# A change to a kernel

A Trainium2 kernel in Tile for eight cores. Each change is traced through the code before it is run; then its result is given, and at the end why.

## The inputs

From the reference program:

~~~python
kernel_name = 'mk_xattn_ffn_d1_seqx_r4_8b2873'
~~~

The reference program's inputs, by name, type and shape, before any split over the cores:

~~~text
x: bfloat16 [32, 128, 256]
ctx_768: bfloat16 [32, 128, 192]
L0_xattn_Wq: bfloat16 [256, 256]
L0_xattn_bq: bfloat16 [256]
L0_xattn_Wk: bfloat16 [192, 256]
L0_xattn_bk: bfloat16 [256]
L0_xattn_Wv: bfloat16 [192, 256]
L0_xattn_bv: bfloat16 [256]
L0_xattn_Wo: bfloat16 [256, 256]
L0_xattn_bo: bfloat16 [256]
L0_ffn_clip_x: bfloat16 [1]
L0_ffn_clip_down: bfloat16 [1]
L0_ffn_w_gate: bfloat16 [704, 256]
L0_ffn_w_up: bfloat16 [704, 256]
L0_ffn_w_down: bfloat16 [256, 704]
~~~

## The kernel

This version passes the check below.

~~~python
import numpy as np
from concourse.libnrt import get_dma_mask_from_physical, logical_to_physical_core_id
import concourse.tile as tile
from concourse import bass, mybir
F32 = mybir.dt.float32
BF16 = mybir.dt.bfloat16
I8 = mybir.dt.int8
AF = mybir.ActivationFunctionType
OP = mybir.AluOpType
AX = mybir.AxisListType
ET = mybir.EngineType
GROUPS = [list(range(8))]
B, T, C, CK, H, D, I = 4, 128, 256, 192, 16, 16, 704
NT = B * T
IR = I // 8
HR = C // 8
ITILES = [(t, 128) for t in range(5)] + [(5, 64)]
MAGIC = 12582912.0
EPS = 1e-5
def input_shard_spec():
    ax = ("core_a", "core_b", "hbm")
    return {
        "x": (ax, None, None),
        "ctx_768": (ax, None, None),
        "L0_ffn_w_gate": (ax, None),
        "L0_ffn_w_up": (ax, None),
        "L0_ffn_w_down": (ax, None),
    }
def kernel(tc, ins, outs):
    nc = tc.nc
    out = outs[0]
    from contextlib import ExitStack
    V, A, P, PE = nc.vector, nc.scalar, nc.gpsimd, nc.tensor
    with ExitStack() as es:
        cst = es.enter_context(tc.sbuf_pool(name="cst", bufs=1))
        sb = es.enter_context(tc.sbuf_pool(name="sb", bufs=1))
        wk = es.enter_context(tc.sbuf_pool(name="wk", bufs=3))
        es.enter_context(tc.manual_schedule(engines={ET.PE, ET.Activation, ET.DVE, ET.Pool, ET.SP}))
        xt = [cst.tile([128, 2, C], BF16, name=f"xt{h}") for h in range(2)]
        ct = [cst.tile([128, 2, CK], BF16, name=f"ct{h}") for h in range(2)]
        wq = cst.tile([128, 2, C], BF16, name="wq")
        bq = cst.tile([1, C], BF16, name="bq")
        wk_ = cst.tile([97, 2, C], BF16, name="wk_")
        wv_ = cst.tile([97, 2, C], BF16, name="wv_")
        wo = cst.tile([128, 2, C], BF16, name="wo")
        bo = cst.tile([128, C], BF16, name="bo")
        clips = cst.tile([1, 2], BF16, name="clips")
        wgu = cst.tile([IR, 2, C], BF16, name="wgu")
        wd = cst.tile([HR, I], BF16, name="wd")
        V.memset(bo[:], 0.0)
        A.dma_start(out=ct[0][:], in_=ins["ctx_768"][0:2].rearrange("b q c -> q b c"))
        nc.sync.dma_start(out=xt[0][:], in_=ins["x"][0:2].rearrange("b q c -> q b c"))
        A.dma_start(out=wk_[0:96, :, :], in_=ins["L0_xattn_Wk"].rearrange("(t p) n -> p t n", p=96))
        nc.sync.dma_start(out=wk_[96:97, 1, :], in_=ins["L0_xattn_bk"][None, :])
        nc.sync.dma_start(out=wq[:], in_=ins["L0_xattn_Wq"].rearrange("(t p) n -> p t n", p=128))
        nc.sync.dma_start(out=bq[:], in_=ins["L0_xattn_bq"][None, :])
        nc.sync.dma_start(out=wv_[0:96, :, :], in_=ins["L0_xattn_Wv"].rearrange("(t p) n -> p t n", p=96))
        nc.sync.dma_start(out=wv_[96:97, 1, :], in_=ins["L0_xattn_bv"][None, :])
        nc.sync.dma_start(out=ct[1][:], in_=ins["ctx_768"][2:4].rearrange("b q c -> q b c"))
        nc.sync.dma_start(out=xt[1][:], in_=ins["x"][2:4].rearrange("b q c -> q b c"))
        nc.sync.dma_start(out=wo[:], in_=ins["L0_xattn_Wo"].rearrange("(t p) n -> p t n", p=128))
        nc.sync.dma_start(out=bo[0:1, :], in_=ins["L0_xattn_bo"][None, :])
        A.preload_act_table_set("natural_log_exp_and_others")
        ident = cst.tile([128, 128], BF16, name="ident")
        identf = cst.tile([128, 128], F32, name="identf")
        mask = cst.tile([128, 2], F32, name="mask")
        warm = cst.tile([128, 512], BF16, name="warm")
        eps_t = cst.tile([128, 1], F32, name="eps_t")
        ones_b = cst.tile([1, 256], BF16, name="ones_b")
        ones_k = cst.tile([128, 128], BF16, name="ones_k")
        cT = sb.tile([97, 2, NT], BF16, name="cT")
        Va = sb.tile([128, B, H, D + 1], BF16, name="Va")
        P.memset(ident[:], 0.0)
        P.affine_select(ident[:], ident[:], [[-1, 128]], OP.not_equal, 1.0, 0, 1)
        V.memset(warm[:], 0.0)
        V.memset(cT[96:97, :, :], 1.0)
        V.memset(eps_t[:], EPS)
        V.memset(ones_b[:], 1.0)
        P.memset(ones_k[:], 1.0)
        V.tensor_reduce(
            mask[:], ident[:].rearrange("p (g a e) -> p a g e", g=4, a=2), AX.XY, OP.add
        )
        P.memset(Va[:, :, :, D : D + 1], 1.0)
        P.dma_start(out=wgu[:, 0, :], in_=ins["L0_ffn_w_gate"][:, :])
        P.dma_start(out=wgu[:, 1, :], in_=ins["L0_ffn_w_up"][:, :])
        P.dma_start(out=wd[:], in_=ins["L0_ffn_w_down"][:, :])
        P.dma_start(out=clips[:, 0:1], in_=ins["L0_ffn_clip_x"][None, :])
        P.dma_start(out=clips[:, 1:2], in_=ins["L0_ffn_clip_down"][None, :])
        P.tensor_copy(identf[:], ident[:])
        xn = sb.tile([128, B, C], BF16, name="xn")
        xnT = sb.tile([128, 2, NT], BF16, name="xnT")
        QT = sb.tile([128, 2, NT], BF16, name="QT")
        Km = sb.tile([128, 2, 2, NT], BF16, name="Km")
        st1 = sb.tile([128, B, 6], F32, name="st1")
        mv1 = sb.tile([128, B, 2], F32, name="mv1")
        rs1 = sb.tile([128, B], F32, name="rs1")
        qb = sb.tile([128, 2], F32, name="qb")
        kraw = sb.tile([128, 2, 2 * T], BF16, name="kraw")
        def rstd_of(rs, mv):
            A.activation(rs, mv, AF.Ln, bias=eps_t[:])
            A.activation(rs, rs, AF.Exp, scale=-0.5)
        x1 = sb.tile([128, B, C], F32, name="x1")
        xn2 = sb.tile([128, B, C], F32, name="xn2")
        amx = sb.tile([128, B + 1], F32, name="amx")
        wdq = sb.tile([HR, I], BF16, name="wdq")
        msg = sb.tile([128, 4, IR], BF16, name="msg")
        msgd = sb.tile([128, 6, HR], BF16, name="msgd")
        ev = sb.tile([128, 4, 8, IR], BF16, name="ev")
        evd = sb.tile([128, 8, 6, HR], BF16, name="evd")
        P.memset(msgd[:], 0.0)
        krow = cst.tile([1, 2, 128], F32, name="krow")
        xq = sb.tile([128, 2, NT], BF16, name="xq")
        xq8 = sb.tile([128, 2, NT], I8, name="xq8")
        xTs = sb.tile([128, 2, 2 * T], F32, name="xTs")
        hT = sb.tile([128, 6, NT], BF16, name="hT")
        amh = sb.tile([128, 2, 6], F32, name="amh")
        V.memset(amh[:], 0.0)
        V.memset(hT[64:128, 5, :], 0.0)
        psA = es.enter_context(tc.psum_pool(name="psA", bufs=1))
        if True:
            def ps(shape, dt, name, tag, bufs):
                return psA.tile(shape, dt, name=name, tag=tag, bufs=bufs)
            misc = lambda shape, dt, name: ps(shape, dt, name, "misc", 3)
            def warm_up(n, w, cols=512):
                for _ in range(n):
                    PE.matmul(w[:, 0:cols], lhsT=warm[:, 0:128], rhs=warm[:, 0:cols], start=True, stop=True)
            def ctx_T(h):
                p = misc([96, 2, 2 * T], BF16, "cps")
                for bb in range(2):
                    for kt in range(2):
                        PE.transpose(p[:, kt, bb * T : (bb + 1) * T], ct[h][:, bb, kt * 96 : (kt + 1) * 96], ident[:])
                A.copy(cT[0:96, :, h * 256 : (h + 1) * 256], p[:])
            def k_mm(h, p, t):
                hs = slice(h * 256, (h + 1) * 256)
                cs = slice(t * 128, (t + 1) * 128)
                PE.matmul(p, lhsT=wk_[0:96, 0, cs], rhs=cT[0:96, 0, hs], start=True, stop=False)
                PE.matmul(p, lhsT=wk_[:, 1, cs], rhs=cT[:, 1, hs], start=False, stop=True)
            def k_evac(h, p, t, par, act):
                o = Km[:, t, par, h * 256 : (h + 1) * 256]
                if act:
                    A.activation(o, p, AF.Copy, scale=mask[:, par : par + 1])
                else:
                    V.tensor_scalar(o, p, mask[:, par : par + 1], None, OP.mult)
            def v_mm(h):
                p = misc([128, 2, C], F32, "vps")
                for bb in range(2):
                    ts = slice((2 * h + bb) * T, (2 * h + bb + 1) * T)
                    PE.matmul(p[:, bb, :], lhsT=cT[0:96, 0, ts], rhs=wv_[0:96, 0, :], start=True, stop=False)
                    PE.matmul(p[:, bb, :], lhsT=cT[:, 1, ts], rhs=wv_[:, 1, :], start=False, stop=True)
                A.copy(Va[:, 2 * h : 2 * h + 2, :, 0:D], p[:].rearrange("p b (h d) -> p b h d", d=D))
            def ln1_stats(h, bb):
                V.bn_stats(st1[:, 2 * h + bb, :], xt[h][:, bb, :])
                V.bn_aggr(mv1[:, 2 * h + bb, :], st1[:, 2 * h + bb, :])
            def ln1_rstd(h):
                rstd_of(rs1[:, 2 * h : 2 * h + 2], mv1[:, 2 * h : 2 * h + 2, 1])
            def x_T(h, p, kt):
                for bb in range(2):
                    PE.transpose(p[:, bb * T : (bb + 1) * T], xn[:, 2 * h + bb, kt * 128 : (kt + 1) * 128], ident[:])
            def q_bias():
                p = ps([128, 2], F32, "qbp", "S", 2)
                for t in range(2):
                    PE.matmul(p[:, t : t + 1], lhsT=bq[:, t * 128 : (t + 1) * 128], rhs=ones_b[:, 0:1], start=True, stop=True)
                V.tensor_scalar(qb[:], p[:], 0.25, None, OP.mult)
            def q_mm(h, p, t):
                hs = slice(h * 256, (h + 1) * 256)
                cs = slice(t * 128, (t + 1) * 128)
                for kt in range(2):
                    PE.matmul(p, lhsT=wq[:, kt, cs], rhs=xnT[:, kt, hs], start=kt == 0, stop=kt == 1)
            U = {}
            def rows(u):
                b, r = divmod(u, 4)
                return slice(b * T, (b + 1) * T), slice(32 * r, 32 * r + 32)
            def S_ST(us, ut):
                mms = [[], []]
                if us is not None:
                    U.setdefault(us, {})["S"] = S = ps([128, 4, T], F32, "S", "S", 2)
                    ts, rs_ = rows(us)
                    for t in range(2):
                        mms[0].append((S[:, 2 * t : 2 * t + 2, :], QT[rs_, t, ts], Km[rs_, t, :, ts], dict(start=True, stop=True)))
                if ut is not None:
                    U.setdefault(ut, {})["ST"] = ST = ps([128, 4, T], F32, "ST", "ST", 3)
                    ts, rs_ = rows(ut)
                    for j in range(4):
                        mms[1].append((
                            ST[:, j, :], Km[rs_, j // 2, j % 2, ts], QT[rs_, j // 2, ts],
                            dict(start=j == 0, stop=False, skip_group_check=True),
                        ))
                for t in range(2):
                    for o, l, r_, kw in mms[0][t : t + 1] + mms[1][2 * t : 2 * t + 2]:
                        PE.matmul(o, lhsT=l, rhs=r_, **kw)
            def S_max(u):
                m = wk.tile([128, 4], BF16, name="m", bufs=4)
                V.tensor_reduce(m[:], U[u]["S"][:], AX.X, OP.max, negate=True)
                U[u]["m"] = m
            def m_mm(u):
                ST, m = U[u]["ST"], U[u]["m"]
                for j in range(4):
                    PE.matmul(
                        ST[:, j, :], lhsT=m[:, j : j + 1].to_broadcast([128, 128]), rhs=ident[:],
                        start=False, stop=True, skip_group_check=True,
                    )
            def exp(u):
                PT = wk.tile([128, 4, T], BF16, name="PT", bufs=4)
                A.activation(PT[:], U[u]["ST"][:], AF.Exp)
                U[u]["PT"] = PT
            O, X = {}, {}
            def PV(u):
                b, r = divmod(u, 4)
                if r == 0:
                    O[b] = misc([128, H, D + 1], F32, "O")
                for j in range(4):
                    h = 8 * (j // 2) + 2 * r + (j % 2)
                    PE.matmul(O[b][:, h, :], lhsT=U[u]["PT"][:, j, :], rhs=Va[:, b, h, :], start=True, stop=True)
            def c1_rec(b):
                rec = wk.tile([128, H, 1], F32, name="rec")
                V.reciprocal(rec[:], O[b][:, :, D : D + 1])
                X.setdefault(b, {})["rec"] = rec
            def c1_mul(b):
                On = wk.tile([128, H, D], BF16, name="On")
                V.tensor_tensor(On[:], O[b][:, :, 0:D], X[b]["rec"][:].to_broadcast([128, H, D]), OP.mult)
                X[b]["On"] = On
            def c2(b):
                p = misc([128, 2, T], BF16, "oT_ps")
                oT = wk.tile([128, 2, T], BF16, name="oT")
                On = X[b]["On"][:].rearrange("p h d -> p (h d)")
                for t in range(2):
                    PE.transpose(p[:, t, :], On[:, t * 128 : (t + 1) * 128], ident[:])
                A.copy(oT[:], p[:])
                X[b]["oT"] = oT
            def c3a(b):
                xp = misc([128, C], F32, "xp")
                PE.matmul(xp[:], lhsT=ident[:], rhs=xt[b // 2][:, b % 2, :], start=True, stop=False)
                PE.matmul(xp[:], lhsT=ones_k[:], rhs=bo[:], start=False, stop=False)
                X.setdefault(b, {})["xp"] = xp
            def c3b(b):
                for t in range(2):
                    PE.matmul(X[b]["xp"][:], lhsT=X[b]["oT"][:, t, :], rhs=wo[:, t, :], start=False, stop=t == 1)
            def c4_stats(b):
                X[b]["st"] = wk.tile([128, 6], F32, name="st2")
                V.bn_stats(X[b]["st"][:], X[b]["xp"][:])
            def c4_aggr(b):
                X[b]["mv"] = wk.tile([128, 2], F32, name="mv2")
                V.bn_aggr(X[b]["mv"][:], X[b]["st"][:])
            def c4_copy(b):
                A.copy(x1[:, b, :], X[b]["xp"][:])
            def c4_rstd(b):
                rs2 = wk.tile([128, 1], F32, name="rs2")
                rstd_of(rs2[:], X[b]["mv"][:, 1:2])
                X[b]["rs"] = rs2
            def c4_nb(b):
                nb2 = wk.tile([128, 1], F32, name="nb2")
                V.tensor_scalar(nb2[:], X[b]["mv"][:, 0:1], -1.0, X[b]["rs"][:], OP.mult, OP.mult)
                X[b]["nb"] = nb2
            def c4_xn2(b):
                P.tensor_scalar(xn2[:, b, :], x1[:, b, :], X[b]["rs"][:], X[b]["nb"][:], OP.mult, OP.add)
            def c4_max(b):
                V.tensor_reduce(amx[:, b : b + 1], xn2[:, b, :], AX.X, OP.max, apply_absolute_value=True)
            W = {}
            am = wk.tile([IR, 3], F32, name="am_w", bufs=1)
            sc = wk.tile([IR, 3], F32, name="sc_w", bufs=1)
            inv = wk.tile([IR, 3], F32, name="inv_w", bufs=1)
            V.memset(am[:], 1.0)
            def w_absmax_gu():
                V.tensor_reduce(am[:, 0:2], wgu[:], AX.X, OP.max, apply_absolute_value=True)
            def w_absmax_d():
                V.tensor_reduce(am[0:HR, 2:3], wd[:], AX.X, OP.max, apply_absolute_value=True)
            def w_scale():
                V.tensor_scalar(sc[:], am[:], 1.0 / 127.0, None, OP.mult)
            def w_inv():
                V.reciprocal(inv[:], sc[:])
            gq = sb.tile([IR, 2, C], BF16, name="gq")
            def w_quant():
                for g in range(2):
                    tmp = wk.tile([IR, C], F32, name="tmp_gu", bufs=2)
                    P.tensor_scalar(tmp[:], wgu[:, g, :], inv[:, g : g + 1], MAGIC, OP.mult, OP.add)
                    P.tensor_scalar(gq[:, g, :], tmp[:], -MAGIC, sc[:, g : g + 1], OP.add, OP.mult)
                tmp = wk.tile([HR, I], F32, name="tmp_d", bufs=1)
                P.tensor_scalar(tmp[:], wd[:], inv[0:HR, 2:3], MAGIC, OP.mult, OP.add)
                P.tensor_scalar(wdq[:], tmp[:], -MAGIC, sc[0:HR, 2:3], OP.add, OP.mult)
            def w_T():
                p = misc([128, 4, IR], BF16, "wps")
                for g in range(2):
                    for kt in range(2):
                        PE.transpose(p[:, 2 * g + kt, :], gq[:, g, kt * 128 : (kt + 1) * 128], ident[0:IR, 0:IR])
                A.copy(msg[:], p[:])
                p = misc([128, 6, HR], BF16, "wpd")
                for t, n in ITILES:
                    PE.transpose(p[0:n, t, :], wdq[:, t * 128 : t * 128 + n], ident[0:HR, 0:HR])
                A.copy(msgd[:, 0:5, :], p[:, 0:5, :])
                A.copy(msgd[0:64, 5, :], p[0:64, 5, :])
            def w_send():
                with tc.collective(replica_groups=GROUPS, shared_outs=[ev[:], evd[:]], sems=2) as cc:
                    r0, r1 = cc.sems
                    inc = cc.remote_dma_broadcast_einops(ev[:], msg[:], remote_sem=r0, repeat="R p g f -> S p g R f")
                    incd = cc.remote_dma_broadcast_einops(evd[:], msgd[:], remote_sem=r1, repeat="R p t f -> S p R t f")
                    cc.wait_inc(r0, inc, acquire=[ev[:]])
                    cc.wait_inc(r1, incd, acquire=[evd[:]])
            wps = ps([128, 512], F32, "warmp", "ST", 3)
            warm_up(6, wps)
            cp = [misc([96, 2 * T], BF16, "cps") for _ in range(2)]
            for kt in range(2):
                for bb in range(2):
                    PE.transpose(cp[kt][:, bb * T : (bb + 1) * T], ct[0][:, bb, kt * 96 : (kt + 1) * 96], ident[:])
            warm_up(1, wps)
            ln1_stats(0, 0)
            ln1_stats(0, 1)
            ln1_rstd(0)
            A.copy(cT[0:96, 0, 0:256], cp[0][:])
            V.tensor_copy(cT[0:96, 1, 0:256], cp[1][:])
            for bb in range(2):
                V.tensor_scalar(xn[:, bb, :], xt[0][:, bb, :], mv1[:, bb, 0:1], rs1[:, bb : bb + 1], OP.subtract, OP.mult)
            kp = [ps([128, 2 * T], F32, "kps", "S", 2) for _ in range(2)]
            k_mm(0, kp[0][:], 0)
            k_mm(0, kp[1][:], 1)
            for par in range(2):
                k_evac(0, kp[0][:], 0, par, True)
            xp_ = [misc([128, 2 * T], BF16, "xps") for _ in range(2)]
            x_T(0, xp_[0], 0)
            x_T(0, xp_[1], 1)
            V.tensor_copy(xnT[:, 0, 0:256], xp_[0][:])
            A.copy(xnT[:, 1, 0:256], xp_[1][:])
            qp = [misc([128, 2 * T], F32, "qps"), ps([128, 2 * T], F32, "qps2", "S", 2)]
            warm_up(1, wps)
            q_bias()
            for par in range(2):
                k_evac(0, kp[1][:], 1, par, False)
            for t in range(2):
                q_mm(0, qp[t][:], t)
            A.activation(QT[:, 0, 0:256], qp[0][:], AF.Identity, bias=qb[:, 0:1], scale=0.25)
            V.tensor_scalar(QT[:, 1, 0:256], qp[1][:], 0.25, qb[:, 1:2], OP.mult, OP.add)
            v_mm(0)
            def bn1(b):
                V.bn_stats(st1[:, b, :], xt[b // 2][:, b % 2, :])
            def ag1(b):
                V.bn_aggr(mv1[:, b, :], st1[:, b, :])
            def xn1(b):
                V.tensor_scalar(xn[:, b, :], xt[b // 2][:, b % 2, :], mv1[:, b, 0:1], rs1[:, b : b + 1], OP.subtract, OP.mult)
            kinv = cst.tile([1, 2], F32, name="kinv")
            def k0():
                A.activation(kinv[:], clips[:], AF.Exp, scale=-1.0)
            def k1():
                V.tensor_scalar(kinv[:], kinv[:], 127.0, 127.0, OP.mult, OP.add)
            def k2():
                V.reciprocal(kinv[:], kinv[:])
            def k3():
                V.tensor_copy(krow[:], kinv[:].unsqueeze(2).to_broadcast([1, 2, 128]))
            def run(tab, u):
                for f, *args in tab.get(u, []):
                    f(*args)
            def k_half1():
                p = misc([128, 2, 2 * T], F32, "kps1")
                for t in range(2):
                    k_mm(1, p[:, t, :], t)
                A.copy(kraw[:], p[:])
                for par in range(2):
                    P.tensor_scalar(Km[:, :, par, 256:512], kraw[:], mask[:, par : par + 1], None, OP.mult)
            def x_half1():
                p = misc([128, 2, 2 * T], BF16, "xps1")
                for kt in range(2):
                    x_T(1, p[:, kt, :], kt)
                A.copy(xnT[:, :, 256:512], p[:])
            def q_half1():
                p = misc([128, 2, 2 * T], F32, "qps1")
                for t in range(2):
                    q_mm(1, p[:, t, :], t)
                for t in range(2):
                    A.activation(QT[:, t, 256:512], p[:, t, :], AF.Identity, bias=qb[:, t : t + 1], scale=0.25)
            WORK = {
                0: [(ctx_T, 1), (bn1, 2), (bn1, 3)],
                1: [(k_half1,), (ag1, 2), (ag1, 3), (ln1_rstd, 1)],
                2: [(xn1, 2), (xn1, 3)],
                3: [(x_half1,), (w_absmax_gu,)],
                4: [(q_half1,), (w_absmax_d,), (k0,)],
                5: [(v_mm, 1), (c1_rec, 0), (w_scale,), (c1_mul, 0)],
                6: [(c2, 0), (c3a, 0), (w_inv,), (w_quant,), (k1,)],
                7: [(c3b, 0), (k2,)],
                8: [(c4_stats, 0), (c4_copy, 0), (k3,)],
                9: [(c1_rec, 1), (c4_aggr, 0), (c1_mul, 1), (c4_rstd, 0)],
                10: [(c2, 1), (c3a, 1)],
                11: [(c3b, 1), (c4_nb, 0), (c4_xn2, 0), (w_T,), (w_send,)],
                12: [(c4_stats, 1), (c4_copy, 1)],
                13: [(c1_rec, 2), (c4_aggr, 1), (c1_mul, 2), (c4_rstd, 1), (c4_max, 0)],
                14: [(c2, 2), (c3a, 2)],
                15: [(c3b, 2), (c4_nb, 1), (c4_xn2, 1)],
            }
            S_ST(0, 0)
            S_ST(1, None)
            S_max(0)
            for u in range(16):
                if u < 15:
                    S_max(u + 1)
                    S_ST(u + 2 if u < 14 else None, u + 1)
                m_mm(u)
                exp(u)
                if u and u < 15:
                    PV(u - 1)
                run(WORK, u)
            PV(14)
            b = 3
            c3a(b)
            PV(15)
            xT = [ps([128, 2, 2 * T], F32, "xT", "ST", 3) for _ in range(2)]
            def xn2_T(b):
                for t in range(2):
                    PE.transpose(xT[b // 2][:, t, (b % 2) * T : (b % 2 + 1) * T], xn2[:, b, t * 128 : (t + 1) * 128], identf[:])
            def c4_xn2_act(b):
                A.activation(xn2[:, b, :], X[b]["xp"][:], AF.Identity, bias=X[b]["nb"][:], scale=X[b]["rs"][:])
            wps = ps([128, 512], F32, "warmp", "S", 2)
            c1_rec(b)
            c1_mul(b)
            c4_stats(2)
            c4_aggr(2)
            xn2_T(0)
            warm_up(2, wps)
            c2(b)
            c4_rstd(2)
            c4_copy(2)
            c4_nb(2)
            c4_xn2_act(2)
            warm_up(1, wps)
            c3b(b)
            warm_up(5, wps)
            xn2_T(1)
            c4_stats(b)
            c4_max(1)
            c4_aggr(b)
            mm = wk.tile([128, 2], F32, name="mm", bufs=1)
            c4_rstd(b)
            V.tensor_reduce(mm[:, 0:1], X[b]["xp"][:], AX.X, OP.max)
            V.tensor_reduce(mm[:, 1:2], X[b]["xp"][:], AX.X, OP.min)
            V.tensor_scalar(amx[:, 3:5], mm[:], X[b]["mv"][:, 0:1], X[b]["rs"][:], OP.subtract, OP.mult)
            c4_max(2)
            xn2_T(2)
            warm_up(5, wps)
            c4_nb(b)
        def max_send(am, nm, behind):
            mine = cst.tile([1, 1], F32, name="mine" + nm)
            every = cst.tile([1, 8], F32, name="every" + nm)
            a1 = cst.tile([128, 1], F32, name="a1" + nm)
            V.tensor_reduce(a1[:], am, AX.X, OP.max, apply_absolute_value=True)
            behind()
            p1 = ps([1, 128], F32, "p1", "S", 2)
            PE.transpose(p1[:], a1[:], identf[:])
            V.tensor_reduce(mine[:], p1[:], AX.X, OP.max)
            with tc.collective(replica_groups=GROUPS, shared_outs=[every[:]], sems=1) as cc:
                (recv,) = cc.sems
                inc = cc.remote_dma_broadcast_einops(every[:], mine[:], remote_sem=recv, repeat="R p f -> S p (R f)")
                cc.wait_inc(recv, inc, acquire=[every[:]])
            return every
        def max_scale(every, k, nm):
            p2 = ps([128, 8], F32, "p2", "S", 2)
            PE.matmul(p2[:], lhsT=k, rhs=every[:], start=True, stop=True)
            s = cst.tile([128, 1], F32, name="s" + nm)
            inv = cst.tile([128, 1], F32, name="inv" + nm)
            V.tensor_reduce(s[:], p2[:], AX.X, OP.max)
            V.reciprocal(inv[:], s[:])
            return s, inv
        def behind_x():
            c4_xn2_act(3)
            A.copy(xTs[:], xT[0][:])
            c4_copy(3)
            A.preload_act_table(AF.Silu)
        everyx = max_send(amx[:], "x", behind_x)
        xn2_T(3)
        warm_up(1, wps)
        sx, invx = max_scale(everyx, krow[:, 0, :], "x")
        warm_up(4, wps)
        V.tensor_scalar(xq8[:, :, 0:256], xTs[:], invx[:], None, OP.mult)
        V.tensor_copy(xq[:, :, 0:256], xq8[:, :, 0:256])
        A.activation(xq8[:, :, 256:512], xT[1][:], AF.Copy, scale=invx[:])
        A.copy(xq[:, :, 256:512], xq8[:, :, 256:512])
        hmin = wk.tile([128, NT], BF16, name="hmin", bufs=1)
        if True:
            def h_min(t, n):
                V.tensor_scalar(hmin[0:n, :], hT[0:n, t, :], 1.0, None, OP.mult, OP.min, accum_out=amh[0:n, 1, t : t + 1])
            for t, n in ITILES:
                G = ps([128, NT], F32, "G", *(("S", 2) if t < 3 else ("ST", 3) if t < 5 else ("S", 2)))
                Up = misc([128, NT], F32, "Up")
                isl = slice(t * 128, t * 128 + n)
                for g, Pt in ((0, G), (1, Up)):
                    for hs in (slice(0, 256), slice(256, 512)) if t == 0 else (slice(0, 512),):
                        for kt in range(2):
                            PE.matmul(
                                Pt[0:n, hs], lhsT=ev[:, 2 * g + kt, :, :].rearrange("p r f -> p (r f)")[:, isl],
                                rhs=xq[:, kt, hs], start=kt == 0, stop=kt == 1,
                            )
                sg = wk.tile([128, NT], F32, name="sg")
                A.activation(sg[0:n, :], G[0:n, :], AF.Silu, scale=sx[0:n, :])
                V.tensor_tensor_reduce(
                    hT[0:n, t, :], Up[0:n, :], sg[0:n, :], sx[0:n, :], -3.0e38, OP.mult, OP.max, accum_out=amh[0:n, 0, t : t + 1]
                )
                if t:
                    h_min(t - 1, 128)
            h_min(5, 64)
        ot = sb.tile([128, B, C], BF16, name="ot")
        every = sb.tile([128, 8, B, C], BF16, name="every")
        hq8 = sb.tile([128, 6, NT], I8, name="hq8")
        hq = sb.tile([128, 6, NT], BF16, name="hq")
        if True:
            wps = ps([128, 512], F32, "warmp", "S", 2)
            warm_up(7, wps)
            everyh = max_send(amh[:].rearrange("p a t -> p (a t)"), "h", lambda: None)
            warm_up(3, wps)
            sh, invh = max_scale(everyh, krow[:, 1, :], "h")
            warm_up(6, wps)
            yps = []
            for b in range(B):
                ts = slice(b * T, (b + 1) * T)
                V.tensor_scalar(hq8[:, :, ts], hT[:, :, ts], invh[:], None, OP.mult)
                A.copy(hq[:, 0:4, ts], hq8[:, 0:4, ts])
                P.tensor_copy(hq[:, 4:6, ts], hq8[:, 4:6, ts])
                yp = ps([128, C], F32, "yp", *(("misc", 3) if b < 3 else ("ST", 3)))
                for t, n in ITILES:
                    PE.matmul(yp[:], lhsT=hq[0:n, t, ts], rhs=evd[0:n, :, t, :], start=t == 0, stop=t == 5)
                yps.append(yp)
            for b in range(B):
                V.scalar_tensor_tensor(ot[:, b, :], yps[b][:], sh[:], x1[:, b, :], OP.mult, OP.add)
            out_b = out.rearrange("(r b) q c -> b q r c", b=B)
            with tc.collective(replica_groups=GROUPS, shared_outs=[every[:]], sems=B) as cc:
                for arm in tc.SwitchCoreId([ET.Pool, ET.SP, ET.Activation], n=128):
                    r = arm.logical % 8
                    phys = [logical_to_physical_core_id(arm.logical - r + k, arm.node_id_4) for k in range(8)]
                    masks = [get_dma_mask_from_physical(p, phys[0]) for p in phys]
                    if r == 0:
                        cc.wait_entry_barrier(synchronizes=[])
                    for b in range(B):
                        if r:
                            cc.remote_dma(
                                every[:, r, b, :], ot[:, b, :], remote_sem=cc.sems[b],
                                pid=phys[0] % 8, routing_id=arm.pa.rid, dma_engine_mask=masks[r],
                            )
                        else:
                            inc = sum(bin(m).count("1") for m in masks[1:])
                            cc.wait_inc(cc.sems[b], inc, acquire=[every[:, :, b, :]])
                            A.dma_start(out=out[b], in_=ot[:, b, :])
                            nc.sync.dma_start(out=out_b[b][:, 1:8, :], in_=every[:, 1:8, b, :])
~~~

## The check

Each version is built for the chip and then run in the instruction-level simulator with its race detector on. The run must end, and the outputs must be finite and agree with the reference within bounds. A version can fail by a data race, a semaphore race, a deadlock, NaN or inf, wrong values, a read of memory that it has not written, or a refusal by the build. The simulator fills memory that was never written with NaN and refuses most reads of bytes that still belong to an earlier tile. Tile gives a tile its slot at its first write; tiles of one tag take their slots in the order in which the code first writes them, while other ready work may be reordered; a deadlock over slots is found when the kernel is built.

## Change 1, to the kernel above

~~~diff
--- before.py
+++ after.py
@@ -195,10 +195,12 @@
             def m_mm(u):
                 ST, m = U[u]["ST"], U[u]["m"]
                 for j in range(4):
-                    PE.matmul(
-                        ST[:, j, :], lhsT=m[:, j : j + 1].to_broadcast([128, 128]), rhs=ident[:],
-                        start=False, stop=True, skip_group_check=True,
-                    )
+                    for r in range(4):
+                        q = slice(32 * r, 32 * r + 32)
+                        PE.matmul(
+                            ST[:, j, q], lhsT=m[q, j : j + 1].to_broadcast([32, 128]), rhs=ident[q, q],
+                            start=False, stop=True, skip_group_check=True,
+                        )
             def exp(u):
                 PT = wk.tile([128, 4, T], BF16, name="PT", bufs=4)
                 A.activation(PT[:], U[u]["ST"][:], AF.Exp)
~~~

### Trace

1. The diff has one hunk, in `m_mm(u)`. The single matmul per `j` into `ST[:, j, :]` (contraction over 128 partitions, 128 columns) becomes four matmuls, `r` = 0..3. Each reads `m[q, j : j + 1].to_broadcast([32, 128])` and `ident[q, q]`, and writes `ST[:, j, q]` with `q = slice(32 * r, 32 * r + 32)`. Buffers touched: `m` (SBUF), `ident` (SBUF), and the PSUM tile of tag "ST". No tag, semaphore or pool changes.

2. Arithmetic. Before, out[k, c] = sum over p of m[p, j]·ident[p, c] = m[c, j]. For j=0, r=0 the new sum runs over p = 0..31 with c = 0..31, giving m[c, 0]. For j=2, r=1 it covers 32..63. For j=3, r=3 it covers p = 96..127, c = 96..127. Every column of every j is added exactly once, because off-diagonal blocks of the identity are zero. The values are unchanged if all writes land.

3. Shapes and operand legality. lhsT is [32, 128], rhs is [32, 32], and out is [128, 32], so K=32, M=128, N=32. Both inputs start at partition 32r, which is one of 0/32/64/96. `S_ST` already reads `QT[rs_, ...]` and `Km[rs_, ...]` at these starts. dtypes stay bf16 into F32. The local `r` shadows nothing used in `m_mm`. No refusal shows here.

4. Accumulation bits. `ST` is opened by `start=j == 0`, which clears the bank's bits; the j=0 matmul then writes, and j=1..3 overwrite and set their own columns. All 512 columns have set bits on all four quadrants before `m_mm`. The added matmuls use `start=False`, so each adds onto its 32 columns. No bit is cleared in between, so this closes on the `start` flags alone.

5. Reads of `m`. `S_max(u)` writes all 128 partitions and 4 columns of `m` before `m_mm(u)` is issued, and `ident` is built at the start. A 32-partition slice reads bytes from the same writers, so no unwritten byte is read.

6. Bank occupancy. `ST = ps([128, 4, T], F32, ...)` is 4·128·4 = 2048 bytes per partition: exactly one bank. All sixteen new matmuls of one `m_mm(u)` write this one bank, and with M=128 they write all four quadrants.

7. Do the four row tiles run in turn or together? At u=0, j=0 the queue holds K=32 matmuls at rows 0, 32, 64, 96, back to back, with different row groups and nothing between. The Trainium skill's TensorE page says that small-K matmuls sliced at `32i:32i+32` land in distinct row groups and run concurrently, with starts about 4 ns apart. Completion in program order does not keep their writes out of the same cycles: 32 columns stream for longer than that gap.

8. Is concurrent writing to one bank allowed? The skill's PSUM page says different row tiles cannot access one PSUM bank at the same time, that the ISA cannot restrict it, and that a pair in one bank × quadrant raises `PSUM_COLLISION`, disjoint columns of a bank being no protection between engines. Tile gives two TensorE instructions only queue order, which does not cover row tiles. No semaphore sits between the four matmuls, so nothing in the code separates them.

9. Does the passing code already mix row tiles in a bank? In `S_ST`, one unit uses a single `rs_`: both S matmuls and all four ST matmuls of a unit share a row group. S of unit u+2 and ST of unit u+1 use different rows but different tiles, hence different banks. The old `m_mm` used all 128 rows, so it conflicts with every row group. The passing code therefore has one row tile per bank; the change breaks exactly that property.

10. Middle and last trips. At u=7, j=1, the rows cycle 0, 32, 64, 96 into the same bank again, and j=2 starts at row 0 straight after row 96. At u=15 it is the same. The pattern occurs 16·16 times, so it does not depend on a rare alignment.

11. Slots and deadlock. ST keeps three slots, S two, and misc three; the order of first writes is unchanged. `exp(u)` still reads after the last `m_mm` write. No new wait cycle appears.

12. Weighing. Arithmetic, bits, legality and slots close. The open fault is the unordered writes of row tiles 0, 32, 64 and 96 into the one bank of `ST`, met first at u=0. The forecast is a PSUM bank conflict reported as a race; the remaining doubt is whether the check models collisions between row tiles.

Verdict before the run: it fails with a data race (chance of passing: 22 in 100).

### Result

The version failed with a data race.

~~~text
concourse.bass_interp.WorkerRaceCondition: Worker process crashed during simulation: 1 (exit code 1), 2 (exit code 1), 3 (exit code 1), 4 (exit code 1), 5 (exit code 1), 6 (exit code 1), 7 (exit code 1), 8 (exit code 1)
Worker 1 raised bass_rust.PsumBankConflict: PSUM bank conflict (core 0): PE WRITE(ST_255) and the earlier PE WRITE(ST_255) both use PSUM bank 2, partitions 0-31, and nothing orders them: the earlier instruction is PE instruction #90 and engine PE is only synchronized with PE instructions through #68. PSUM collision: two Tensor Engine matmuls from different row tiles (stationary operands at SBUF partitions 0 and 32, tiling mode 32x128) write the same PSUM bank quadrant (partitions 0-127 and 0-127) without ordering. The PE array runs different row tiles of one tiling mode concurrently; on trn2 t [cut]
Prior Instruction I-277 :  PE Matmult out=[dt.float32@ST_255_set:[[512, 128], [1, 32]]] in=[dt.bfloat16@ident_132_set:[[128, 32], [1, 32]], dt.bfloat16@m_265_set:[[4, 32], [0, 128]]] start_tensor_calc=False stop_tensor_calc=True tile_size=(32, 128) tile_position=(0, 0) ldweights=False  layer=timed_kernel
Current Instruction I-278 :  PE Matmult out=[dt.float32@ST_255_set+32:[[512, 128], [1, 32]]] in=[dt.bfloat16@ident_132_set+4128:[[128, 32], [1, 32]], dt.bfloat16@m_265_set+128:[[4, 32], [0, 128]]] start_tensor_calc=False stop_tensor_calc=True tile_size=(32, 128) tile_position=(32, 0) ldweights=False  layer=timed_kernel
Prior Instruction Traceback:
File "kernel.py", line 395, in kernel
m_mm(u)
File "kernel.py", line 200, in m_mm
PE.matmul(
~~~

## Why change 1 failed

Another version passed the same check. Against the failing version:

~~~diff
--- before.py
+++ after.py
@@ -195,12 +195,10 @@
             def m_mm(u):
                 ST, m = U[u]["ST"], U[u]["m"]
                 for j in range(4):
-                    for r in range(4):
-                        q = slice(32 * r, 32 * r + 32)
-                        PE.matmul(
-                            ST[:, j, q], lhsT=m[q, j : j + 1].to_broadcast([32, 128]), rhs=ident[q, q],
-                            start=False, stop=True, skip_group_check=True,
-                        )
+                    PE.matmul(
+                        ST[:, j, :], lhsT=m[:, j : j + 1].to_broadcast([128, 128]), rhs=ident[:],
+                        start=False, stop=True, skip_group_check=True,
+                    )
             def exp(u):
                 PT = wk.tile([128, 4, T], BF16, name="PT", bufs=4)
                 A.activation(PT[:], U[u]["ST"][:], AF.Exp)
@@ -285,6 +283,7 @@
                     for kt in range(2):
                         PE.transpose(p[:, 2 * g + kt, :], gq[:, g, kt * 128 : (kt + 1) * 128], ident[0:IR, 0:IR])
                 A.copy(msg[:], p[:])
+            def w_Td():
                 p = misc([128, 6, HR], BF16, "wpd")
                 for t, n in ITILES:
                     PE.transpose(p[0:n, t, :], wdq[:, t * 128 : t * 128 + n], ident[0:HR, 0:HR])
@@ -369,7 +368,7 @@
                     A.activation(QT[:, t, 256:512], p[:, t, :], AF.Identity, bias=qb[:, t : t + 1], scale=0.25)
             WORK = {
                 0: [(ctx_T, 1), (bn1, 2), (bn1, 3)],
-                1: [(k_half1,), (ag1, 2), (ag1, 3), (ln1_rstd, 1)],
+                1: [(ag1, 2), (ag1, 3), (ln1_rstd, 1), (k_half1,)],
                 2: [(xn1, 2), (xn1, 3)],
                 3: [(x_half1,), (w_absmax_gu,)],
                 4: [(q_half1,), (w_absmax_d,), (k0,)],
@@ -379,8 +378,8 @@
                 8: [(c4_stats, 0), (c4_copy, 0), (k3,)],
                 9: [(c1_rec, 1), (c4_aggr, 0), (c1_mul, 1), (c4_rstd, 0)],
                 10: [(c2, 1), (c3a, 1)],
-                11: [(c3b, 1), (c4_nb, 0), (c4_xn2, 0), (w_T,), (w_send,)],
-                12: [(c4_stats, 1), (c4_copy, 1)],
+                11: [(c3b, 1), (c4_nb, 0), (c4_xn2, 0), (w_T,)],
+                12: [(w_Td,), (w_send,), (c4_stats, 1), (c4_copy, 1)],
                 13: [(c1_rec, 2), (c4_aggr, 1), (c1_mul, 2), (c4_rstd, 1), (c4_max, 0)],
                 14: [(c2, 2), (c3a, 2)],
                 15: [(c3b, 2), (c4_nb, 1), (c4_xn2, 1)],
@@ -397,6 +396,8 @@
                 if u and u < 15:
                     PV(u - 1)
                 run(WORK, u)
+                if u < 15:
+                    PE.matmul(U[u + 1]["ST"][:, 0:2, :], lhsT=warm[:, 0:128], rhs=warm[:, 0:256], start=False, stop=False, skip_group_check=True)
             PV(14)
             b = 3
             c3a(b)
~~~

The new inner loop in `m_mm` issues four matmuls for each `j`, with `lhsT=m[q, j : j + 1]` and `rhs=ident[q, q]` at partitions 0, 32, 64 and 96. Each contracts over 32 partitions, so each takes its own row tile. All write the single-bank tile `ST`, and with 128 output partitions each write covers every quadrant.

The message names the first pair. I-277 has tile_position (0, 0) and I-278 has (32, 0); both have tile_size (32, 128) and write `ST_255` in bank 2. Their columns are disjoint, 0 to 31 and 32 to 63, but the conflict goes by bank and quadrant, not by address. PE is synchronized with itself only through #68, while the earlier write is #90, so nothing orders the two.

The deciding rule is on the PSUM page of the Trainium skill and in the message: different row tiles of one tiling mode may not write one bank quadrant at the same time, and software must order them. Queue order on TensorE does not.

Hunk 1 of the repair restores one matmul over all 128 partitions per `j`. It is a cure: no pair of row tiles is left in `m_mm`. The fault belongs to the chip as well as to the check. The skill page reports error 1004 for such pairs at 4 or more columns per matmul, and these write 32; the kernel itself was not run there.

The trace in hindsight. The forecast was right. Steps 7 and 8 decided it: concurrent row tiles, one bank, no semaphore between them.

Step 2 is right. Step 9 is false in "one row tile per bank": the passing code also writes each `ST` bank with the 128-row matmuls of `m_mm`, so a bank sees a 32-row and a 128-row tile; the right statement is that all 32-row matmuls into one `S` or `ST` tile start at the same partition. Step 10 is false in "16·16 times": that is the number of matmuls, 256, while the cycle of rows 0, 32, 64, 96 occurs once per `j`, so 16·4 = 64 times.

The result settles the doubt in step 12 whether the check models row-tile collisions: it does.

To carry over. When one matmul is split along the contraction into 32-partition slices, check whether slices at different start partitions write one PSUM bank with nothing ordering them; disjoint columns and TensorE queue order do not protect them.
